# Edge-attribute product regrouped into 64×64 PE tiles with paired attribute loads, and more one-hot chunks in the first layer

A Trainium2 kernel in raw Bass, reviewed for correctness before it was run.

## The reference

~~~python
import numpy as np
import jax
import jax.numpy as jnp
def _softmax(x, axis=-1):
    return jax.nn.softmax(x, axis=axis)
def _gelu(x):
    return jax.nn.gelu(x, approximate=True)
def _silu(x):
    return jax.nn.silu(x)
def _sigmoid(x):
    return jax.nn.sigmoid(x)
def _layernorm(x, axis=-1, eps=1e-05):
    m = jnp.mean(x, axis=axis, keepdims=True)
    v = jnp.var(x, axis=axis, keepdims=True)
    return (x - m) / jnp.sqrt(v + eps)
def _scatter_add(tgt, idx, src, axis=0):
    return tgt.at[idx].add(src)
def _segment_sum(src, seg, n):
    return jax.ops.segment_sum(src, seg, n)
kernel_name = 'mk_gnn_resnorm_d1_gnn_r32_bbb970'
def setup_inputs(seed: int=0):
    np.random.seed(seed)
    _w = jnp.asarray
    def _rec_inputs():
        import jax
        import jax.numpy as jnp
        _gk = jax.random.key(seed)
        x = -0.000202 + 1 * jax.random.normal(jax.random.fold_in(_gk, 1), (3125, 64), jnp.float32)
        _s = jax.random.randint(jax.random.fold_in(_gk, 2), (50000,), 0, 3125, jnp.int32)
        _d = jax.random.randint(jax.random.fold_in(_gk, 3), (50000,), 0, 3125, jnp.int32)
        _loop = jnp.arange(3125, dtype=jnp.int32)
        src = jnp.concatenate([_s, _d, _loop])
        dst = jnp.concatenate([_d, _s, _loop])
        _o = jnp.argsort(dst, stable=True)
        src = src[_o]
        dst = dst[_o]
        edge_attr_64 = -5.16925e-05 + 1.00005 * jax.random.normal(jax.random.fold_in(_gk, 11), (103125, 64), jnp.float32)
        return (x, src, dst, edge_attr_64)
    x, src, dst, edge_attr_64 = _rec_inputs()
    def _L0_gnn_setup():
        import jax, jax.numpy as jnp
        import numpy as np
        N = 3125
        E = 50000
        C = 64
        H = 64
        L = 4
        EPS_MSG = 1e-07
        LN_EPS = 1e-05
        def _layernorm(x, g, b):
            mu = jnp.mean(x, axis=-1, keepdims=True)
            var = jnp.mean(jnp.square(x - mu), axis=-1, keepdims=True)
            return (x - mu) * jax.lax.rsqrt(var + LN_EPS) * g + b
        def _genconv(h, edge_attr, src, dst, w1, b1, g1, bb1, w2, b2, t):
            msg = jax.nn.relu(h[src] + edge_attr) + EPS_MSG
            m = msg * t
            seg_max = jax.lax.stop_gradient(jax.ops.segment_max(m, dst, num_segments=N))
            ex = jnp.exp(m - seg_max[dst])
            denom = jax.ops.segment_sum(ex, dst, num_segments=N)
            alpha = ex / (denom[dst] + 1e-16)
            agg = jax.ops.segment_sum(msg * alpha, dst, num_segments=N)
            out = h + agg
            z = jax.nn.relu(_layernorm(out @ w1 + b1, g1, bb1))
            return z @ w2 + b2
        key = jax.random.key(seed)
        ks = jax.random.split(key, 16)
        s = 0.05
        return {'x': jax.random.normal(ks[0], (N, C), jnp.float32), 'edge_index': jax.random.randint(ks[1], (2, E), 0, N, jnp.int32), 'edge_attr': jax.random.normal(ks[2], (E, C), jnp.float32), 'enc_node_w': jax.random.normal(ks[3], (C, H), jnp.float32) * s, 'enc_node_b': jnp.zeros((H,), jnp.float32), 'enc_edge_w': jax.random.normal(ks[4], (C, H), jnp.float32) * s, 'enc_edge_b': jnp.zeros((H,), jnp.float32), 'ln_g': jnp.ones((L, H), jnp.float32), 'ln_b': jnp.zeros((L, H), jnp.float32), 'mlp1_w': jax.random.normal(ks[5], (L, H, 2 * H), jnp.float32) * s, 'mlp1_b': jnp.zeros((L, 2 * H), jnp.float32), 'mlp_ln_g': jnp.ones((L, 2 * H), jnp.float32), 'mlp_ln_b': jnp.zeros((L, 2 * H), jnp.float32), 'mlp2_w': jax.random.normal(ks[6], (L, 2 * H, H), jnp.float32) * s, 'mlp2_b': jnp.zeros((L, H), jnp.float32), 't': jnp.ones((L,), jnp.float32)}
    _L0_gnn_all = _L0_gnn_setup()
    _L0_gnn_in = {k: v for k, v in _L0_gnn_all.items() if k in ('enc_node_w', 'enc_node_b', 'enc_edge_w', 'enc_edge_b', 'ln_g', 'ln_b', 'mlp1_w', 'mlp1_b', 'mlp_ln_g', 'mlp_ln_b', 'mlp2_w', 'mlp2_b', 't')}
    del _L0_gnn_all
    return {'x': x, 'src': src, 'dst': dst, 'edge_attr_64': edge_attr_64, 'L0_gnn_enc_node_w': _L0_gnn_in['enc_node_w'], 'L0_gnn_enc_node_b': _L0_gnn_in['enc_node_b'], 'L0_gnn_enc_edge_w': _L0_gnn_in['enc_edge_w'], 'L0_gnn_enc_edge_b': _L0_gnn_in['enc_edge_b'], 'L0_gnn_ln_g': _L0_gnn_in['ln_g'], 'L0_gnn_ln_b': _L0_gnn_in['ln_b'], 'L0_gnn_mlp1_w': _L0_gnn_in['mlp1_w'], 'L0_gnn_mlp1_b': _L0_gnn_in['mlp1_b'], 'L0_gnn_mlp_ln_g': _L0_gnn_in['mlp_ln_g'], 'L0_gnn_mlp_ln_b': _L0_gnn_in['mlp_ln_b'], 'L0_gnn_mlp2_w': _L0_gnn_in['mlp2_w'], 'L0_gnn_mlp2_b': _L0_gnn_in['mlp2_b'], 'L0_gnn_t': _L0_gnn_in['t']}
def reference(x, src, dst, edge_attr_64, L0_gnn_enc_node_w, L0_gnn_enc_node_b, L0_gnn_enc_edge_w, L0_gnn_enc_edge_b, L0_gnn_ln_g, L0_gnn_ln_b, L0_gnn_mlp1_w, L0_gnn_mlp1_b, L0_gnn_mlp_ln_g, L0_gnn_mlp_ln_b, L0_gnn_mlp2_w, L0_gnn_mlp2_b, L0_gnn_t):
    import jax
    import jax.numpy as jnp
    def _L0_gnn_ref(x, edge_index, edge_attr, enc_node_w, enc_node_b, enc_edge_w, enc_edge_b, ln_g, ln_b, mlp1_w, mlp1_b, mlp_ln_g, mlp_ln_b, mlp2_w, mlp2_b, t):
        import jax, jax.numpy as jnp
        import numpy as np
        N = 3125
        E = 50000
        C = 64
        H = 64
        L = 4
        EPS_MSG = 1e-07
        LN_EPS = 1e-05
        def _layernorm(x, g, b):
            mu = jnp.mean(x, axis=-1, keepdims=True)
            var = jnp.mean(jnp.square(x - mu), axis=-1, keepdims=True)
            return (x - mu) * jax.lax.rsqrt(var + LN_EPS) * g + b
        def _genconv(h, edge_attr, src, dst, w1, b1, g1, bb1, w2, b2, t):
            msg = jax.nn.relu(h[src] + edge_attr) + EPS_MSG
            m = msg * t
            seg_max = jax.lax.stop_gradient(jax.ops.segment_max(m, dst, num_segments=N))
            ex = jnp.exp(m - seg_max[dst])
            denom = jax.ops.segment_sum(ex, dst, num_segments=N)
            alpha = ex / (denom[dst] + 1e-16)
            agg = jax.ops.segment_sum(msg * alpha, dst, num_segments=N)
            out = h + agg
            z = jax.nn.relu(_layernorm(out @ w1 + b1, g1, bb1))
            return z @ w2 + b2
        src, dst = (edge_index[0], edge_index[1])
        h = x @ enc_node_w + enc_node_b
        e = edge_attr @ enc_edge_w + enc_edge_b
        h = _genconv(h, e, src, dst, mlp1_w[0], mlp1_b[0], mlp_ln_g[0], mlp_ln_b[0], mlp2_w[0], mlp2_b[0], t[0])
        for i in range(1, L):
            z = jax.nn.relu(_layernorm(h, ln_g[i], ln_b[i]))
            h = h + _genconv(z, e, src, dst, mlp1_w[i], mlp1_b[i], mlp_ln_g[i], mlp_ln_b[i], mlp2_w[i], mlp2_b[i], t[i])
        return jax.nn.relu(_layernorm(h, ln_g[0], ln_b[0]))
    edge_index = jnp.stack([src, dst])
    x = _layernorm(x + _L0_gnn_ref(x, edge_index, edge_attr_64, L0_gnn_enc_node_w, L0_gnn_enc_node_b, L0_gnn_enc_edge_w, L0_gnn_enc_edge_b, L0_gnn_ln_g, L0_gnn_ln_b, L0_gnn_mlp1_w, L0_gnn_mlp1_b, L0_gnn_mlp_ln_g, L0_gnn_mlp_ln_b, L0_gnn_mlp2_w, L0_gnn_mlp2_b, L0_gnn_t), axis=-1)
    return x
_drawn_inputs = setup_inputs
def setup_inputs(seed=0):
    import zlib
    import numpy as np
    out = dict(_drawn_inputs(seed))
    spreads = {'L0_gnn_enc_node_b': (0.0, 0.1),
     'L0_gnn_enc_edge_b': (0.0, 0.1),
     'L0_gnn_ln_g': (1.0, 0.2),
     'L0_gnn_ln_b': (0.0, 0.1),
     'L0_gnn_mlp1_b': (0.0, 0.1),
     'L0_gnn_mlp_ln_g': (1.0, 0.2),
     'L0_gnn_mlp_ln_b': (0.0, 0.1),
     'L0_gnn_mlp2_b': (0.0, 0.1),
     'L0_gnn_t': (1.0, 0.6)}
    factors = {}
    for name, (base, spread) in spreads.items():
        noise = np.random.default_rng([zlib.crc32(name.encode()), seed]).standard_normal(out[name].shape)
        drawn = base * np.exp(spread * noise) if base else spread * noise
        out[name] = jnp.asarray(drawn.astype(out[name].dtype))
    for name, factor in factors.items():
        out[name] = (out[name] * factor).astype(out[name].dtype)
    return out
~~~

## The kernel before

This version passed the check below.

Parts that the change does not touch are left out, as marked.

~~~python
import concourse.bass as bass
from concourse import mybir
from contextlib import ExitStack
P = 128
F = 64
HID = 128
LAYERS = 4
NODES = 3125
EDGES = 103125
NT = -(-NODES // P)
NP_ROWS = NT * P
HALVES = 2
CH = 1024
KT = CH // P
BANK = 512
SLOTS = 3
XS = 4
SQ = 32
NSQ = CH // SQ
FB = F // SQ
NSTORE = P // SQ
EA = -(-EDGES // HALVES)
EB = EDGES - EA
COLS = -(-EA // BANK) * BANK
NBLK = -(-COLS // CH)
TAIL = [512, 512, 256, 128, 128]
WIDTHS = [CH] * ((COLS - sum(TAIL)) // CH) + TAIL
STARTS = [sum(WIDTHS[:_c]) for _c in range(len(WIDTHS))]
NCH = len(WIDTHS)
ROWS = P // HALVES
RC = COLS // ROWS
SKIP = (COLS - EA) // P
BOUNDARY_ROW = NBLK * CH * HALVES
ZERO_ROW = BOUNDARY_ROW + 1
TABLE_ROWS = BOUNDARY_ROW + 2
EPS_MSG = 1e-7
LN_EPS = 1e-5
BIG = 1.5e38
FAR = 1 << 20
GROUPS = [(0, 3), (3, 4), (7, 4), (11, 4), (15, 4), (19, 4), (23, 2)]
NG = len(GROUPS)
TG = 4
H0_GROUPS = [(0, 7), (7, 7), (14, 7), (21, 4)]
KEY_SLOTS = 3
KEEP_CHUNKS = 2
KEEP_SLOTS = 2
NKEEP = -(-NCH // KEEP_CHUNKS)
GB = 5
PIECES_1H = NT // GB
SPLIT = 2
PARTS = [(0, SPLIT), (SPLIT, PIECES_1H)]
HOT_SLOTS = 2
BIT_SLOTS = 3
FIRST_CHOSEN = [c for c in range(NCH) if c % 2 == 0 and 4 <= c <= 48]
CHOSEN = [c for c in range(NCH) if c < 2 or (c % 2 == 0 or c % 8 == 5) and 4 <= c <= 48]
BUILD_SLOT = {0: 50, 1: 52}
BANKS = sorted(set(FIRST_CHOSEN + CHOSEN), key=lambda c: BUILD_SLOT.get(c, c))
BANK_SLOTS = [BUILD_SLOT.get(c, c) for c in BANKS]
NB1H = len(BANKS)
PART_SCALE = [2.0 ** 14, 2.0 ** 13, 2.0 ** 11, 2.0 ** 7, 2.0 ** -1]
BANK_COLS = HALVES * BANK
SUB = NB1H * BANK_COLS // P
assert ROWS * RC == COLS and sum(n for _, n in GROUPS) == NT and sum(n for _, n in H0_GROUPS) == NT
def width(c):
    return WIDTHS[c]
def tiles(c):
    return width(c) // P
def first_tile(c):
    return SKIP if c == 0 else 0
# ... lines 70 to 75 left out
def pieces_before(layer, c):
    past = len(FIRST_CHOSEN) + (layer - 1) * len(CHOSEN) if layer > 0 else 0
    return PIECES_1H * (past + sum(k < c for k in chosen(layer)))
def hot_slot(c):
    return CHOSEN.index(c) % HOT_SLOTS
def loads_before(layer, c):
    per_layer = sum(hot_slot(k) == hot_slot(c) for k in CHOSEN)
    return (layer - 1) * per_layer + CHOSEN.index(c) // HOT_SLOTS
def gathered_tiles(layer, c):
    return BANK // P if c in chosen(layer) else tiles(c)
def block_of(c):
    return STARTS[c] // CH, STARTS[c] % CH
def keep_chunks(b):
    return range(b * KEEP_CHUNKS, min((b + 1) * KEEP_CHUNKS, NCH))
GATHERS_UP_TO = []
for _g in range(LAYERS * NCH):
    _c = _g % NCH
    GATHERS_UP_TO.append((GATHERS_UP_TO[_g - SLOTS] if _g >= SLOTS else 0) + HALVES * (gathered_tiles(_g // NCH, _c) - first_tile(_c)))
assert sum(WIDTHS) == COLS and NCH % SLOTS == 0 and NCH % 2 == 0 and NT % GB == 0 and SUB * P == NB1H * BANK_COLS
assert all(tiles(c) == KT for c in BANKS) and min(BANK_SLOTS) >= 4 and SKIP < BANK // P
def gnn_kernel(nc, x_nodes, x_t, dst_stream, src_tiles, src_banks, attr_t, enc_node_w, enc_node_b, enc_edge_w, enc_edge_b,
               ln_g, ln_b, mlp1, mlp_ln_g, mlp_ln_b, mlp2_w, mlp2_b, t_in,
# ... lines 98 to 100 left out
    ALU, ACT, AX = mybir.AluOpType, mybir.ActivationFunctionType, mybir.AxisListType
# ... lines 102 to 106 left out
    with ExitStack() as ctx:
        def sb(name, shape, dt=f32):
            return ctx.enter_context(nc.sbuf_tensor(name, shape, dt))
        def slots(name, n, shape, dt=f32):
            return [sb(f"{name}{s}", shape, dt) for s in range(n)]
        def sem(name):
            return ctx.enter_context(nc.semaphore(name))
        def sems(name, n):
            return [sem(f"{name}{s}") for s in range(n)]
        ident = sb("ident", [P, P])
        ones = sb("ones", [P, P])
        eps_col = sb("eps_col", [P, 1])
        enc_edge2 = sb("enc_edge2", [P, P])
        edge_bias = sb("edge_bias", [P, 1])
        enc_node = sb("enc_node", [F + 1, F])
        w1 = sb("w1", [F + 1, LAYERS, HID])
        w2 = sb("w2", [HID, LAYERS, F])
        b2 = sb("b2", [P, LAYERS, F])
        w1_mean = sb("w1_mean", [F + 1, LAYERS])
        w2_mean = sb("w2_mean", [HID, LAYERS])
        b2_mean = sb("b2_mean", [P, LAYERS])
        g1c = sb("g1c", [HID, LAYERS])
        b1c = sb("b1c", [HID, LAYERS])
        lng = sb("lng", [P, LAYERS, F])
        lnb = sb("lnb", [P, LAYERS, F])
        tcol = sb("tcol", [P, LAYERS])
        keep8 = slots("keep", KEEP_SLOTS, [P, KEEP_CHUNKS * CH], u8)
        one_hot = sb("one_hot", [P, PIECES_1H, GB, BANK_COLS], fp8)
        z_parts = sb("z_parts", [P, NT, 3, F], bf16)
        scale_of = sb("scale_of", [P, NT])
        bit_value = sb("bit_value", [P, GB])
        lane_off = sb("lane_off", [P, 1])
        idx = sb("idx", [P, NBLK * KT * HALVES], i32)
        attr = slots("attr", SLOTS, [P, CH])
        gath = slots("gath", SLOTS, [P, KT * HALVES * F])
        msg = slots("msg", SLOTS, [P, CH])
        decay = slots("decay", SLOTS, [P, CH])
        top = slots("top", 2, [P, 1])
        state_all = sb("state_all", [P, 2, 2, CH])
        state = [state_all[:, s] for s in range(2)]
        rows_all = sb("rows_all", [P, 2, NSQ, 2, SQ])
        rows = [rows_all[:, s] for s in range(2)]
        below = state_all[:, :, :, :].rearrange("p a b c -> p (a b c)")[:, 0:NT * P].rearrange("p (t r) -> p t r", r=P)
# ... lines 150 to 160 left out
        BW = BANK_COLS // 4
        HOT_WORDS = PIECES_1H * GB * BANK_COLS // 4
        N_SHARED, N_AGG, N_BITS = 4 * TG * HID + 4 * TG * F, NT * 2 * F, (PIECES_1H + 1) * BW
# ... lines 164 to 166 left out
        hot = [one_hot, between[:, 0:HOT_WORDS].bitcast(fp8).rearrange("p (i k c) -> p i k c", i=PIECES_1H, k=GB)]
        def carve(at, n, inner):
            return shared[:, at:at + TG * inner * n].rearrange("p (s t e) -> p s t e", s=n, e=inner)
        hid_all, nb_all = carve(0, 2, HID), carve(4 * TG * HID, 2, F)
        hid, nb = [hid_all[:, s] for s in range(2)], [nb_all[:, s] for s in range(2)]
        hidT = [shared[:, (2 + s) * TG * HID:(3 + s) * TG * HID] for s in range(2)]
        z_rest = shared[:, 0:NT * F].rearrange("p (t f) -> p t f", f=F)
        bits_now = [shared[:, 0:N_BITS], between[:, N_SHARED + N_AGG:N_SHARED + N_AGG + N_BITS], sb("bits_third", [P, N_BITS])[:, :]]
        bits_words = [b.bitcast(i32) for b in bits_now]
        lane_bytes = [b[:, PIECES_1H * BW:(PIECES_1H + 1) * BW].bitcast(u8) for b in bits_now]
        lane_bits = [shared[:, (PIECES_1H + 1) * BW:(PIECES_1H + 1 + GB) * BW].bitcast(i32),
                     x_sb[:, :, :].rearrange("p t f -> p (t f)")[:, 0:GB * BW].bitcast(i32)]
        lane_miss = shared[:, (PIECES_1H + 1 + GB) * BW:(PIECES_1H + 2 + GB) * BW].bitcast(u8)
        node_in = slots("node_in", 2, [P, TG, F])
        inT = slots("inT", 2, [F + 1, TG * P])
        sq1 = [gath[1][:, s * TG * HID:(s + 1) * TG * HID].rearrange("p (t e) -> p t e", e=HID) for s in range(2)]
        sq2 = slots("sq2", 2, [P, TG, F])
        sq3 = [attr[2][:, s * TG * F:(s + 1) * TG * F].rearrange("p (t f) -> p t f", f=F) for s in range(2)]
        zn = slots("zn", 2, [P, TG, F])
        yn = [attr[s][:, 0:TG * F].rearrange("p (t f) -> p t f", f=F) for s in range(2)]
        var1, sd1, rstd1 = (slots(n, 2, [P, TG]) for n in ("var1", "sd1", "rstd1"))
        var2, sd2, rstd2 = (slots(n, 2, [P, TG]) for n in ("var2", "sd2", "rstd2"))
        var3, sd3, rstd3, mean3 = (slots(n, 2, [P, TG]) for n in ("var3", "sd3", "rstd3", "mean3"))
        agg_parts = agg.rearrange("p t (f q j) -> p t f q j", q=2, j=SQ)
        agg_flat = between[:, N_SHARED:N_SHARED + N_AGG]
        keys = agg_flat[:, 0:RC]
        key_rows = [agg_flat[:, (1 + i) % KEY_SLOTS * RC:((1 + i) % KEY_SLOTS + 1) * RC] for i in range(KEY_SLOTS)]
# ... lines 194 to 222 left out
        X = [ctx.enter_context(nc.psum_tensor(f"X{s}", [P, CH], f32)) for s in range(XS)]
# ... lines 224 to 233 left out
        pool_set, ident_set, zero_stored = sem("pool_set"), sem("ident_set"), sem("zero_stored")
        keep_ready, keep_stored, keep_landed = sem("keep_ready"), sem("keep_stored"), sems("keep_landed", KEEP_SLOTS)
        banks_landed, bits_steps, bits_ready, bits_stored = sem("banks_landed"), sem("bits_steps"), sem("bits_ready"), sem("bits_stored")
        bits_landed, off_lane, spread, built = sems("bits_landed", BIT_SLOTS), sem("off_lane"), sem("spread"), sem("built")
        used, hot_stored, hot_landed = sem("used"), sems("hot_stored", len(PARTS)), [sems(f"hot_landed{s}_", len(PARTS)) for s in range(HOT_SLOTS)]
        split_steps, z_split, attr_used = sem("split_steps"), sem("z_split"), sem("attr_used")
        keys_stored, prep = sem("keys_stored"), sem("prep")
        diag_ready, bounds_ready, h0_ready, h0_copied = sem("diag_ready"), sem("bounds_ready"), sem("h0_ready"), sem("h0_copied")
        rows_found, keys_gathered = sem("rows_found"), sems("keys_gathered", KEY_SLOTS)
        keys_counted, counted_under, pos_ready = sem("keys_counted"), sem("counted_under"), sem("pos_ready")
        centred, weights_ready = sem("centred"), sem("weights_ready")
        z_shifted, z_ready, z_stored = sem("z_shifted"), sem("z_ready"), sem("z_stored")
        attr_landed, gathered, stored = sems("attr_landed", SLOTS), sems("gathered", SLOTS), sems("stored", 2)
        x_ready, msg_ready, tm_ready, pen_ready = sem("x_ready"), sem("msg_ready"), sem("tm_ready"), sem("pen_ready")
        first_max, run_max, last_max, shifted = sem("first_max"), sem("run_max"), sem("last_max"), sem("shifted")
        above_ready, exp_ready, below_ready, decay_ready = sem("above_ready"), sem("exp_ready"), sem("below_ready"), sem("decay_ready")
        weighted, den_ready, num_ready = sem("weighted"), sem("den_ready"), sem("num_ready")
        den_turned, rows_ready = sem("den_turned"), sem("rows_ready")
        ends_t, ends_shifted, ends_exped, ends_step = sem("ends_t"), sem("ends_shifted"), sem("ends_exped"), sem("ends_step")
        ends_ready, ends_stored = sem("ends_ready"), sem("ends_stored")
        agg_gathered = sems("agg_gathered", NG)
        nb_ready = sem("nb_ready")
        node_step, in_ready, in_t, in_copied = sem("node_step"), sem("in_ready"), sem("in_t"), sem("in_copied")
# ... lines 257 to 262 left out
        N_X, N_DST, N_CONST, N_PARAM = 3, 6, 3, 7
        PREP_CHUNKS = range(1, 1 + NT)
        @block.sync
        def _(sp):
            sp.dma_start(enc_node[0:F, :], enc_node_w).then_inc(x_landed, 16)
            sp.dma_start(enc_node[F:F + 1, :], enc_node_b).then_inc(x_landed, 16)
            sp.dma_start(xT[0:F, :], x_t).then_inc(x_landed, 16)
            for h in range(HALVES):
                sp.dma_start(dnow[h * ROWS:(h + 1) * ROWS, :], dst_now[h]).then_inc(dst_landed, 16)
                sp.dma_start(dbef[h * ROWS:(h + 1) * ROWS, :], dst_before[h]).then_inc(dst_landed, 16)
                sp.dma_start(last_i[:, h:h + 1], dst_stream[h:h + 1, COLS:COLS + 1].broadcast_to([P, 1])).then_inc(dst_landed, 16)
            sp.dma_start(idx[:, :], src_tiles).then_inc(idx_landed, 16)
            sp.wait_ge(consts_set, 1)
            for h in range(HALVES):
                sp.dma_start(enc_edge2[h * F:(h + 1) * F, h * F:(h + 1) * F], enc_edge_w).then_inc(consts_landed, 16)
            sp.dma_start(edge_bias[:, :], enc_edge_b).then_inc(consts_landed, 16)
            def load_attr(g):
                if g >= SLOTS:
                    sp.wait_ge(attr_used, g - SLOTS + 1)
                c = g % NCH
                blk, at = block_of(c)
                sp.dma_start(attr[g % SLOTS][:, 0:width(c)], attr_t[blk * P:(blk + 1) * P, at:at + width(c)])\
                    .then_inc(attr_landed[g % SLOTS], 16)
            def load_keep(k):
                layer, b = k // NKEEP, k % NKEEP
                if k >= KEEP_SLOTS:
                    layer_was, b_was = (k - KEEP_SLOTS) // NKEEP, (k - KEEP_SLOTS) % NKEEP
                    sp.wait_ge(pen_ready, layer_was * NCH + keep_chunks(b_was)[-1] + 1)
                at = STARTS[keep_chunks(b)[0]]
                n = sum(width(c) for c in keep_chunks(b))
                for h in range(HALVES):
                    sp.dma_start(keep8[k % KEEP_SLOTS][h * F:(h + 1) * F, 0:n],
                                 keep_stream[h][:, at:at + n].broadcast_to([F, n])).then_inc(keep_landed[k % KEEP_SLOTS], 16)
            def store_rows(layer, c, parts):
                g = layer * NCH + c
                blk, at = block_of(c)
# ... lines 299 to 301 left out
                for a in parts:
                    sp.dma_start(rows_by_chunk[blk, a, :, b0:b0 + n, :],
                                 rows[g % 2][a * SQ:(a + 1) * SQ, 0:n].rearrange("i b q j -> i b (q j)")).then_inc(stored[g % 2], 16)
            def load_bits(n):
                if n == 0:
                    sp.wait_ge(bits_stored, 16)
                    sp.wait_ge(z_split, 1)
                if n >= BIT_SLOTS:
                    sp.wait_ge(built, (n - BIT_SLOTS + 1) * PIECES_1H)
                sp.dma_start(bits_now[n % BIT_SLOTS].bitcast(u8).rearrange("p (r c) -> p r c", c=BANK_COLS),
                             bits_dram[:, n * BANK_COLS:(n + 1) * BANK_COLS].unsqueeze(0)
                             .broadcast_to([P, PIECES_1H + 1, BANK_COLS])).then_inc(bits_landed[n % BIT_SLOTS], 16)
            def store_part(n, part):
                a, b = PARTS[part]
                sp.wait_ge(built, n * PIECES_1H + b)
                sp.dma_start(one_hot_dram[n * P:(n + 1) * P, a:b], one_hot[:, a:b]).then_inc(hot_stored[part], 16)
            load_attr(0)
            sp.wait_ge(consts_set, 4)
            sp.wait_ge(keep_ready, 1)
            for h in range(HALVES):
                sp.dma_start(keep_stream[h][:, 0:COLS].rearrange("o (r c) -> (o r) c", c=RC),
                             keepc[h * ROWS:(h + 1) * ROWS, :]).then_inc(keep_stored, 16)
            for i, (t, n) in enumerate(H0_GROUPS):
                sp.wait_ge(h0_copied, i + 1)
                sp.dma_start(z_rows[:, t:t + n, :], z_sb[:, t:t + n, :]).then_inc(z_stored, 16)
            sp.wait_ge(keep_stored, 16 * HALVES)
            load_keep(0)
            sp.dma_start(tcol[:, :], t_in.broadcast_to([P, LAYERS])).then_inc(t_landed, 16)
            sp.wait_ge(keep_ready, 2)
            sp.dma_start(keys_dram, keys).then_inc(keys_stored, 16)
            load_attr(1)
            load_attr(2)
            for k in range(1, KEEP_SLOTS):
                load_keep(k)
            sp.wait_ge(rows_found, 1)
            sp.dma_start(src_i, src_banks).then_inc(banks_landed, 16)
            sp.wait_ge(bits_ready, 1)
            sp.dma_start(bits_dram.rearrange("r (q c) -> q r c", c=SUB), bits).then_inc(bits_stored, 16)
            load_bits(0)
            for n in range(1, BIT_SLOTS):
                load_bits(n)
            sp.dma_start(w1[:, :, :], mlp1).then_inc(params_landed, 16)
            sp.dma_start(w2[:, :, :], mlp2_w).then_inc(params_landed, 16)
            sp.dma_start(b2[:, :, :], mlp2_b.broadcast_to([P, LAYERS, F])).then_inc(params_landed, 16)
            sp.dma_start(g1c[:, :], mlp_ln_g).then_inc(params_landed, 16)
            sp.dma_start(b1c[:, :], mlp_ln_b).then_inc(params_landed, 16)
            sp.dma_start(lng[:, :, :], ln_g.broadcast_to([P, LAYERS, F])).then_inc(params_landed, 16)
            sp.dma_start(lnb[:, :, :], ln_b.broadcast_to([P, LAYERS, F])).then_inc(params_landed, 16)
            sp.dma_start(rows_table[ZERO_ROW:ZERO_ROW + 1, :], zero_row[:, :]).then_inc(zero_stored, 16)
            loaded = 3
            for layer in range(LAYERS):
                for c in range(NCH):
                    g = layer * NCH + c
                    if c % KEEP_CHUNKS == 0 and c < NCH - KEEP_CHUNKS and layer * NKEEP + c // KEEP_CHUNKS >= 1:
                        load_keep(layer * NKEEP + c // KEEP_CHUNKS + KEEP_SLOTS - 1)
                    while loaded <= min(g + SLOTS + 2, (layer + 1) * NCH + SLOTS - 1, LAYERS * NCH - 1):
                        load_attr(loaded)
                        loaded += 1
                    if layer == 0:
                        for part in (1, 0):
                            n = bank_built_for(c + 2 + (part == 0))
                            if n is not None:
                                store_part(n, part)
                        n = bank_built_for(c + 2)
                        if n is not None and n + BIT_SLOTS < NB1H:
                            load_bits(n + BIT_SLOTS)
                    if layer == LAYERS - 1 and c == 0:
                        sp.wait_ge(built, NB1H * PIECES_1H)
                        sp.dma_start(x_sb[:, :, :], x_nodes).then_inc(nodes_landed, 16)
# ... lines 371 to 389 left out
        def _(pool):
# ... lines 391 to 400 left out
            def gather_keys(i):
                if i == 0:
                    pool.wait_ge(rows_found, 1)
                    pool.wait_ge(keys_stored, 16)
                if i >= KEY_SLOTS:
# ... lines 406 to 410 left out
            for layer in range(LAYERS):
# ... lines 412 to 416 left out
                for c in range(NCH):
                    g = layer * NCH + c
                    s = g % SLOTS
                    if g >= SLOTS:
                        pool.wait_ge(x_ready, g - SLOTS + 1)
                    settle()
                    for n in range(first_tile(c) * HALVES, gathered_tiles(layer, c) * HALVES):
                        col = STARTS[c] // P * HALVES + n
                        pool.indirect_dma_start(out=gath[s][:, n * F:(n + 1) * F], out_offset=None, in_=z_table,
                                                in_offset=bass.IndirectOffsetOnAxis(ap=idx[:, col:col + 1], axis=0))\
                            .then_inc(gathered[s], 16)
                    if layer == 0 and c in PREP_CHUNKS:
                        gather_keys(c - PREP_CHUNKS[0])
                pool.wait_ge(stored[0], 16 * NSTORE * ((layer + 1) * NCH // 2 + ((layer + 1) * NCH) % 2))
                pool.wait_ge(stored[1], 16 * NSTORE * ((layer + 1) * NCH // 2))
                pool.wait_ge(ends_stored, 16 * (layer + 1))
                if layer == 0:
# ... lines 434 to 442 left out
        def _(pe):
            pe.wait_ge(x_landed, 16 * N_X)
            pe.wait_ge(consts_set, 3)
            for i, (t0, n) in enumerate(H0_GROUPS):
                for t in range(t0, t0 + n):
                    last = nc.tensor.matmul(h0_bank[i][:, (t - t0) * F:(t - t0 + 1) * F], xT[:, t * P:(t + 1) * P],
                                            enc_node[:, :], start=True, stop=True)
                last.then_inc(h0_ready, 1)
            pe.wait_ge(diag_ready, 1)
            nc.tensor.matmul(conv_bank[0][:, 0:P], ones[:, :], diag[:, :], start=True, stop=True).then_inc(bounds_ready, 1)
            pe.wait_ge(consts_landed, 16 * N_CONST)
            pe.wait_ge(pool_set, 2)
            pe.wait_ge(h0_copied, len(H0_GROUPS))
            def edge_product(layer, c):
                g = layer * NCH + c
                s = g % SLOTS
                pe.wait_ge(attr_landed[s], 16 * (g // SLOTS + 1))
                if g >= XS:
                    pe.wait_ge(num_ready, g - XS + 1)
                for b in range(0, width(c), BANK):
                    last = nc.tensor.matmul(X[g % XS][:, b:b + BANK], enc_edge2[:, :], attr[s][:, b:b + BANK],
                                            start=True, stop=False)
                last.then_inc(attr_used, 1)
            def add_by_one_hot(layer, c, part):
                x = X[(layer * NCH + c) % XS]
                if part == 0 and c == chosen(layer)[0]:
                    pe.wait_ge(z_split, layer + 1)
                if layer == 0:
                    bank = one_hot
                else:
                    bank = hot[hot_slot(c)]
                    pe.wait_ge(hot_landed[hot_slot(c)][part], 16 * (loads_before(layer, c) + 1))
                for i in range(*PARTS[part]):
                    if layer == 0:
                        pe.wait_ge(built, bank_of(c) * PIECES_1H + i + 1)
                    for k in range(GB):
                        for third in range(3):
                            for h in range(HALVES):
                                last = nc.tensor.matmul(x[h * F:(h + 1) * F, BANK:CH], z_parts[:, i * GB + k, third, :],
                                                        bank[:, i, k, h * BANK:(h + 1) * BANK], start=False,
                                                        stop=(i * GB + k == NT - 1 and third == 2))
                    last.then_inc(used, 1)
            def add_rows(layer, c):
                g = layer * NCH + c
                s = g % SLOTS
                pe.wait_ge(gathered[s], 16 * GATHERS_UP_TO[g])
                for k in range(gathered_tiles(layer, c)):
                    last = nc.tensor.matmul(X[g % XS][:, k * P:(k + 1) * P], gath[s][:, k * P:(k + 1) * P], ident[:, :],
                                            is_transpose=True, start=False,
                                            stop=((k + 1) * P % BANK == 0 or k + 1 == tiles(c)))
                last.then_inc(x_ready, 1)
            def turn_z(q, i, n):
                if q >= 2:
                    pe.wait_ge(in_copied, q - 1)
                for k in range(n):
                    nc.tensor.matmul(in_bank[q % 2][0:F, k * P:(k + 1) * P], z_sb[:, GROUPS[i][0] + k, :], ident[:, :],
                                     is_transpose=True, start=k == 0, stop=False)
            def turn_in(q, n):
                pe.wait_ge(in_ready, q + 1)
                for k in range(n):
                    last = nc.tensor.matmul(in_bank[q % 2][0:F, k * P:(k + 1) * P], node_in[q % 2][:, k, :], ident[:, :],
                                            is_transpose=True, start=False, stop=k == n - 1)
                last.then_inc(in_t, 1)
            def hidden(q, i, n, layer):
                pe.wait_ge(in_copied, q + 1)
                for k in range(n):
                    last = nc.tensor.matmul(hid_bank[q % 2][:, k * HID:(k + 1) * HID], inT[q % 2][:, k * P:(k + 1) * P],
                                            w1[:, layer, :], start=True, stop=True)
                last.then_inc(hidden_ready, 1)
            def turn_hid(q, i, n):
                pe.wait_ge(hid_ready, q + 1)
                for k in range(n):
                    last = nc.tensor.transpose(turn_bank[q % 2][:, k * P:(k + 1) * P], hid[q % 2][:, k, :], ident[:, :])
                last.then_inc(hid_t, 1)
            def convolve(q, i, n, layer):
                pe.wait_ge(hid_copied, q + 1)
                for k in range(n):
                    last = nc.tensor.matmul(conv_bank[q % 2][:, k * F:(k + 1) * F], hidT[q % 2][:, k * P:(k + 1) * P],
                                            w2[:, layer, :], start=True, stop=True)
                last.then_inc(conv_ready, 1)
            for layer in range(LAYERS):
                if layer > 0:
                    pe.wait_ge(h_added, layer * NG)
                edge_product(layer, 0)
                edge_product(layer, 1)
# ... lines 528 to 543 left out
                w = width(NCH - 1)
                pe.wait_ge(last_max, g + 1)
                pe.wait_ge(num_ready, g - XS + 2)
                nc.tensor.matmul(ends_at(layer)[:, 0:P], top[g % 2][:, :], ident[:, :], start=True, stop=True).then_inc(ends_t, 1)
                pe.wait_ge(num_ready, g + 1)
                for n in range(2):
                    last = nc.tensor.matmul(ends_at(layer)[:, (n + 1) * P:(n + 2) * P], state[g % 2][:, n, w - 1:w], ident[:, :],
                                            start=True, stop=True)
                last.then_inc(ends_t, 1)
                pe.wait_ge(ends_ready, layer + 1)
                if layer == 0:
                    pe.wait_ge(weights_ready, 1)
                turn_z(layer * NG, 0, GROUPS[0][1])
                for i in range(NG + 1):
# ... lines 558 to 569 left out
        def _(act):
            def penalties(layer, c):
# ... lines 572 to 574 left out
                k, at = layer * NKEEP + c // KEEP_CHUNKS, STARTS[c] - STARTS[c - c % KEEP_CHUNKS]
                act.wait_ge(keep_landed[k % KEEP_SLOTS], 16 * HALVES * (k // KEEP_SLOTS + 1))
                if g >= SLOTS:
                    act.wait_ge(num_ready, g - SLOTS + 1)
                nc.scalar.activation(decay[s][:, 0:w], keep8[k % KEEP_SLOTS][:, at:at + w], ACT.Copy,
                                     scale=BIG, bias=-BIG).then_inc(pen_ready, 1)
            def messages(layer, c):
# ... lines 582 to 585 left out
                if g >= SLOTS:
                    act.wait_ge(weighted, g - SLOTS + 1)
                nc.scalar.activation(msg[s][:, 0:w], X[g % XS][:, 0:w], ACT.Relu, bias=edge_bias[:, :]).then_inc(msg_ready, 1)
                act.wait_ge(msg_ready, g + 1)
                nc.scalar.activation(X[g % XS][:, 0:w], msg[s][:, 0:w], ACT.Copy, scale=tcol[:, layer:layer + 1])\
# ... lines 591 to 616 left out
            def count_keys(i):
                if i == 0:
                    act.wait_ge(rows_found, 1)
                act.wait_ge(keys_gathered[i % KEY_SLOTS], 16 * (i // KEY_SLOTS + 1))
                if i > 0:
# ... lines 622 to 627 left out
            def load_part(layer, j, part):
# ... lines 629 to 631 left out
                if j >= HOT_SLOTS:
                    act.wait_ge(used, pieces_before(layer, CHOSEN[j - HOT_SLOTS]) + b)
                else:
                    act.wait_ge(used, pieces_before(layer, 0))
# ... lines 636 to 649 left out
            def square_hidden(q, n):
                act.wait_ge(hidden_ready, q + 1)
                for k in range(n):
                    last = nc.scalar.activation(sq1[q % 2][:, k, :], hid_bank[q % 2][:, k * HID:(k + 1) * HID], ACT.Square,
                                                accum_out=var1[q % 2][:, k:k + 1])
                last.then_inc(var1_ready, 1)
            def square_h(q, t, n):
                act.wait_ge(h_added, q + 1)
                for k in range(n):
                    last = nc.scalar.activation(sq2[q % 2][:, k, :], h_sb[:, t + k, :], ACT.Square, accum_out=var2[q % 2][:, k:k + 1])
                last.then_inc(var2_ready, 1)
            def deviation(count, ready, var, sd, n, scale, done):
                act.wait_ge(ready, count)
# ... lines 663 to 670 left out
            def square_y(i, n):
                act.wait_ge(y_ready, i + 1)
                for k in range(n):
                    last = nc.scalar.activation(sq3[i % 2][:, k, :], yn[i % 2][:, k, :], ACT.Square, accum_out=var3[i % 2][:, k:k + 1])
                last.then_inc(var3_ready, 1)
            def write_out(i, t, n):
                act.wait_ge(rstd3_ready, i + 1)
                for k in range(n):
                    last = nc.scalar.activation(x_sb[:, t + k, :], yn[i % 2][:, k, :], ACT.Copy, scale=rstd3[i % 2][:, k:k + 1])
                last.then_inc(fin_ready, 1)
            for i, (t, n) in enumerate(H0_GROUPS):
                act.wait_ge(h0_ready, i + 1)
                nc.scalar.activation(z_sb[:, t:t + n, :], h0_bank[i][:, 0:n * F].rearrange("p (t f) -> p t f", f=F), ACT.Copy)\
                    .then_inc(h0_copied, 1)
            act.wait_ge(consts_landed, 16 * N_CONST)
            act.wait_ge(consts_set, 5)
            for layer in range(LAYERS):
# ... lines 688 to 725 left out
                for a in range(NSTORE // 2, NSTORE):
                    act.dma_start(rows_by_chunk[blk, a, :, b0:b0 + n, :],
                                  rows[g % 2][a * SQ:(a + 1) * SQ, 0:n].rearrange("i b q j -> i b (q j)")).then_inc(stored[g % 2], 16)
                nc.scalar.activation(sd3[0][:, 0:1], eps_col[:, :], ACT.Sqrt)
                if layer == 0:
# ... lines 731 to 758 left out
        def _(dve):
            v = nc.vector
            class Steps:
# ... lines 762 to 768 left out
                def link(self, ins):
                    self.mark(ins)
                    self.wait()
            v.memset(enc_edge2[:, :], 0.0).then_inc(consts_set, 1)
            v.memset(ones[:, :], 1.0).then_inc(consts_set, 1)
            v.memset(xT[F:F + 1, :], 1.0).then_inc(consts_set, 1)
# ... lines 775 to 812 left out
            p.link(v.tensor_scalar(row_f[:, :], row_f[:, :], float(ROWS - 1), None, ALU.add))
            v.tensor_copy(row_i[:, :], row_f[:, :]).then_inc(rows_found, 1)
            def turn_state(layer, c, q, done):
                g = layer * NCH + c
# ... lines 817 to 849 left out
            def numerator_sums(layer, c):
# ... lines 851 to 853 left out
                if g >= 2:
                    dve.wait_ge(stored[g % 2], 16 * NSTORE * (g // 2))
                turn_state(layer, c, 0, den_turned)
                dve.wait_ge(weighted, g + 1)
# ... lines 858 to 922 left out
            def find_positions():
                dve.wait_ge(keys_counted, NT)
                dve.wait_ge(rows_found, 1)
                p.link(v.tensor_tensor(cnt_eq[:, :], cnt_le[:, :], cnt_eq[:, :], ALU.subtract))
                p.mark(v.tensor_scalar(cnt_eq[:, :], cnt_eq[:, :], 1.0, None, ALU.min))
# ... lines 928 to 1057 left out
def kernel(x, src, dst, edge_attr_64, L0_gnn_enc_node_w, L0_gnn_enc_node_b, L0_gnn_enc_edge_w, L0_gnn_enc_edge_b,
# ... lines 1059 to 1067 left out
    x_pad[:NODES] = x
    def streams(a, front):
        s = np.zeros((HALVES, front + COLS) + a.shape[1:], a.dtype)
        s[0, front + COLS - EA:] = a[:EA]
        s[1, front + COLS - EB:] = a[EA:][::-1]
        return s
    def chunked(a):
        s = np.zeros((HALVES, NBLK * CH) + a.shape[2:], a.dtype)
        s[:, :COLS] = a
        return s.reshape((HALVES, NBLK) + ((CH,) if a.ndim > 2 else (KT, P)) + a.shape[2:])
    dst_s = streams(dst, 1)
    dst_s[0, :1 + COLS - EA] = -1
    dst_s[1, :1 + COLS - EB] = FAR
    dst_s[0, 0], dst_s[1, 0] = -2, 2 * FAR
    src_s = chunked(streams(src, 0)).transpose(3, 1, 2, 0).reshape(P, NBLK * KT * HALVES)
    src_b = np.stack([streams(src, 0)[:, c * CH + BANK:(c + 1) * CH] for c in BANKS]).reshape(P, SUB)
    attr_s = chunked(streams(attr, 0)).transpose(1, 0, 3, 2).reshape(NBLK * P, CH)
    nxt = list(range(1, LAYERS)) + [0]
    mlp1 = np.concatenate([arr(L0_gnn_mlp1_w), arr(L0_gnn_mlp1_b)[:, None, :]], axis=1)
    arrays = {
        "x_nodes": x_pad.reshape(NT, P, F).transpose(1, 0, 2),
        "x_t": x_pad.T,
        "dst_stream": dst_s,
        "src_tiles": src_s,
        "src_banks": src_b,
        "attr_t": attr_s,
        "enc_node_w": arr(L0_gnn_enc_node_w),
        "enc_node_b": arr(L0_gnn_enc_node_b).reshape(1, F),
        "enc_edge_w": arr(L0_gnn_enc_edge_w),
        "enc_edge_b": np.concatenate([arr(L0_gnn_enc_edge_b)] * HALVES).reshape(P, 1),
# ... lines 1098 to 1108 left out
    args = [nc.dram_tensor(k, a.shape, mybir.dt.from_np(a.dtype), kind="ExternalInput").ap() for k, a in arrays.items()]
    f32 = mybir.dt.float32
    args.append(nc.dram_tensor("z_table", (NP_ROWS, F), f32).ap())
    args.append(nc.dram_tensor("rows_table", (TABLE_ROWS, 2 * F), f32).ap())
    args.append(nc.dram_tensor("keep_dram", (HALVES, COLS), mybir.dt.uint8).ap())
    args.append(nc.dram_tensor("keys_dram", (P, RC), f32).ap())
    args.append(nc.dram_tensor("bits_dram", (PIECES_1H + 1, NB1H * BANK_COLS), mybir.dt.uint8).ap())
    args.append(nc.dram_tensor("one_hot_dram", (NB1H * P, PIECES_1H, GB, BANK_COLS), mybir.dt.float8e5).ap())
    args.append(nc.dram_tensor("y_out", (NODES, F), f32, kind="ExternalOutput").ap())
# ... lines 1118 to 1121 left out
~~~

## The change

The edge encoder's product no longer uses a 128×128 block-diagonal weight that is half zeros. The host lays each chunk out so that its two 512-column banks sit on partitions 0–63 and 64–127, and four K=64, M=64 matmuls, one per bank and stream half, fill the four quarters of the PE array. Attribute loads then move two chunks per DMA into two double-width slots, and the keep loads are issued one chunk earlier. The PE time saved goes to two more one-hot chunks (17 and 33) and to using the odd one-hot chunks from 5 on in layer 0 as well.

~~~diff
--- before.py
+++ after.py
@@ -49,11 +49,13 @@
 PIECES_1H = NT // GB
 SPLIT = 2
 PARTS = [(0, SPLIT), (SPLIT, PIECES_1H)]
 HOT_SLOTS = 2
+PAIR_SLOTS = 2
+PAIRS = NCH // 2
 BIT_SLOTS = 3
-FIRST_CHOSEN = [c for c in range(NCH) if c % 2 == 0 and 4 <= c <= 48]
-CHOSEN = [c for c in range(NCH) if c < 2 or (c % 2 == 0 or c % 8 == 5) and 4 <= c <= 48]
+FIRST_CHOSEN = [c for c in range(NCH) if (c % 2 == 0 or c % 8 == 5 or c in (17, 33)) and 4 <= c <= 48]
+CHOSEN = [c for c in range(NCH) if c < 2 or (c % 2 == 0 or c % 8 == 5 or c in (17, 33)) and 4 <= c <= 48]
 BUILD_SLOT = {0: 50, 1: 52}
 BANKS = sorted(set(FIRST_CHOSEN + CHOSEN), key=lambda c: BUILD_SLOT.get(c, c))
 BANK_SLOTS = [BUILD_SLOT.get(c, c) for c in BANKS]
 NB1H = len(BANKS)
@@ -84,8 +86,14 @@
 def gathered_tiles(layer, c):
     return BANK // P if c in chosen(layer) else tiles(c)
 def block_of(c):
     return STARTS[c] // CH, STARTS[c] % CH
+def attr_cols(c):
+    return HALVES * min(width(c), BANK)
+def attr_at(c):
+    return attr_cols(c - 1) if c % 2 else 0
+def attr_parts(c):
+    return P if width(c) == CH else F
 def keep_chunks(b):
     return range(b * KEEP_CHUNKS, min((b + 1) * KEEP_CHUNKS, NCH))
 GATHERS_UP_TO = []
 for _g in range(LAYERS * NCH):
@@ -115,9 +123,9 @@
             return [sem(f"{name}{s}") for s in range(n)]
         ident = sb("ident", [P, P])
         ones = sb("ones", [P, P])
         eps_col = sb("eps_col", [P, 1])
-        enc_edge2 = sb("enc_edge2", [P, P])
+        enc_edge2 = sb("enc_edge2", [P, F])
         edge_bias = sb("edge_bias", [P, 1])
         enc_node = sb("enc_node", [F + 1, F])
         w1 = sb("w1", [F + 1, LAYERS, HID])
         w2 = sb("w2", [HID, LAYERS, F])
@@ -136,9 +144,9 @@
         scale_of = sb("scale_of", [P, NT])
         bit_value = sb("bit_value", [P, GB])
         lane_off = sb("lane_off", [P, 1])
         idx = sb("idx", [P, NBLK * KT * HALVES], i32)
-        attr = slots("attr", SLOTS, [P, CH])
+        attr = slots("attr", PAIR_SLOTS, [P, 2 * CH])
         gath = slots("gath", SLOTS, [P, KT * HALVES * F])
         msg = slots("msg", SLOTS, [P, CH])
         decay = slots("decay", SLOTS, [P, CH])
         top = slots("top", 2, [P, 1])
@@ -180,9 +188,9 @@
         node_in = slots("node_in", 2, [P, TG, F])
         inT = slots("inT", 2, [F + 1, TG * P])
         sq1 = [gath[1][:, s * TG * HID:(s + 1) * TG * HID].rearrange("p (t e) -> p t e", e=HID) for s in range(2)]
         sq2 = slots("sq2", 2, [P, TG, F])
-        sq3 = [attr[2][:, s * TG * F:(s + 1) * TG * F].rearrange("p (t f) -> p t f", f=F) for s in range(2)]
+        sq3 = [attr[s][:, CH:CH + TG * F].rearrange("p (t f) -> p t f", f=F) for s in range(2)]
         zn = slots("zn", 2, [P, TG, F])
         yn = [attr[s][:, 0:TG * F].rearrange("p (t f) -> p t f", f=F) for s in range(2)]
         var1, sd1, rstd1 = (slots(n, 2, [P, TG]) for n in ("var1", "sd1", "rstd1"))
         var2, sd2, rstd2 = (slots(n, 2, [P, TG]) for n in ("var2", "sd2", "rstd2"))
@@ -242,9 +250,9 @@
         rows_found, keys_gathered = sem("rows_found"), sems("keys_gathered", KEY_SLOTS)
         keys_counted, counted_under, pos_ready = sem("keys_counted"), sem("counted_under"), sem("pos_ready")
         centred, weights_ready = sem("centred"), sem("weights_ready")
         z_shifted, z_ready, z_stored = sem("z_shifted"), sem("z_ready"), sem("z_stored")
-        attr_landed, gathered, stored = sems("attr_landed", SLOTS), sems("gathered", SLOTS), sems("stored", 2)
+        attr_landed, gathered, stored = sems("attr_landed", PAIR_SLOTS), sems("gathered", SLOTS), sems("stored", 2)
         x_ready, msg_ready, tm_ready, pen_ready = sem("x_ready"), sem("msg_ready"), sem("tm_ready"), sem("pen_ready")
         first_max, run_max, last_max, shifted = sem("first_max"), sem("run_max"), sem("last_max"), sem("shifted")
         above_ready, exp_ready, below_ready, decay_ready = sem("above_ready"), sem("exp_ready"), sem("below_ready"), sem("decay_ready")
         weighted, den_ready, num_ready = sem("weighted"), sem("den_ready"), sem("num_ready")
@@ -273,17 +281,17 @@
                 sp.dma_start(last_i[:, h:h + 1], dst_stream[h:h + 1, COLS:COLS + 1].broadcast_to([P, 1])).then_inc(dst_landed, 16)
             sp.dma_start(idx[:, :], src_tiles).then_inc(idx_landed, 16)
             sp.wait_ge(consts_set, 1)
             for h in range(HALVES):
-                sp.dma_start(enc_edge2[h * F:(h + 1) * F, h * F:(h + 1) * F], enc_edge_w).then_inc(consts_landed, 16)
+                sp.dma_start(enc_edge2[h * F:(h + 1) * F, :], enc_edge_w).then_inc(consts_landed, 16)
             sp.dma_start(edge_bias[:, :], enc_edge_b).then_inc(consts_landed, 16)
-            def load_attr(g):
-                if g >= SLOTS:
-                    sp.wait_ge(attr_used, g - SLOTS + 1)
-                c = g % NCH
-                blk, at = block_of(c)
-                sp.dma_start(attr[g % SLOTS][:, 0:width(c)], attr_t[blk * P:(blk + 1) * P, at:at + width(c)])\
-                    .then_inc(attr_landed[g % SLOTS], 16)
+            def load_attr_pair(k):
+                if k >= PAIR_SLOTS:
+                    sp.wait_ge(attr_used, 2 * (k - PAIR_SLOTS + 1))
+                c = k % PAIRS * 2
+                parts, n = attr_parts(c), attr_at(c + 1) + attr_cols(c + 1)
+                sp.dma_start(attr[k % PAIR_SLOTS][0:parts, 0:n], attr_t[k % PAIRS * P:k % PAIRS * P + parts, 0:n])\
+                    .then_inc(attr_landed[k % PAIR_SLOTS], 16)
             def load_keep(k):
                 layer, b = k // NKEEP, k % NKEEP
                 if k >= KEEP_SLOTS:
                     layer_was, b_was = (k - KEEP_SLOTS) // NKEEP, (k - KEEP_SLOTS) % NKEEP
@@ -314,9 +322,9 @@
             def store_part(n, part):
                 a, b = PARTS[part]
                 sp.wait_ge(built, n * PIECES_1H + b)
                 sp.dma_start(one_hot_dram[n * P:(n + 1) * P, a:b], one_hot[:, a:b]).then_inc(hot_stored[part], 16)
-            load_attr(0)
+            load_attr_pair(0)
             sp.wait_ge(consts_set, 4)
             sp.wait_ge(keep_ready, 1)
             for h in range(HALVES):
                 sp.dma_start(keep_stream[h][:, 0:COLS].rearrange("o (r c) -> (o r) c", c=RC),
@@ -328,10 +336,9 @@
             load_keep(0)
             sp.dma_start(tcol[:, :], t_in.broadcast_to([P, LAYERS])).then_inc(t_landed, 16)
             sp.wait_ge(keep_ready, 2)
             sp.dma_start(keys_dram, keys).then_inc(keys_stored, 16)
-            load_attr(1)
-            load_attr(2)
+            load_attr_pair(1)
             for k in range(1, KEEP_SLOTS):
                 load_keep(k)
             sp.wait_ge(rows_found, 1)
             sp.dma_start(src_i, src_banks).then_inc(banks_landed, 16)
@@ -347,16 +354,18 @@
             sp.dma_start(b1c[:, :], mlp_ln_b).then_inc(params_landed, 16)
             sp.dma_start(lng[:, :, :], ln_g.broadcast_to([P, LAYERS, F])).then_inc(params_landed, 16)
             sp.dma_start(lnb[:, :, :], ln_b.broadcast_to([P, LAYERS, F])).then_inc(params_landed, 16)
             sp.dma_start(rows_table[ZERO_ROW:ZERO_ROW + 1, :], zero_row[:, :]).then_inc(zero_stored, 16)
-            loaded = 3
+            loaded = PAIR_SLOTS
             for layer in range(LAYERS):
                 for c in range(NCH):
                     g = layer * NCH + c
-                    if c % KEEP_CHUNKS == 0 and c < NCH - KEEP_CHUNKS and layer * NKEEP + c // KEEP_CHUNKS >= 1:
-                        load_keep(layer * NKEEP + c // KEEP_CHUNKS + KEEP_SLOTS - 1)
-                    while loaded <= min(g + SLOTS + 2, (layer + 1) * NCH + SLOTS - 1, LAYERS * NCH - 1):
-                        load_attr(loaded)
+                    if c == 0 and layer > 0:
+                        load_keep(layer * NKEEP + KEEP_SLOTS - 1)
+                    if (c + 1) % KEEP_CHUNKS == 0 and c + 1 < NCH - KEEP_CHUNKS:
+                        load_keep(layer * NKEEP + (c + 1) // KEEP_CHUNKS + KEEP_SLOTS - 1)
+                    while loaded <= min((g + 5) // 2, (layer + 1) * PAIRS + PAIR_SLOTS - 1, LAYERS * PAIRS - 1):
+                        load_attr_pair(loaded)
                         loaded += 1
                     if layer == 0:
                         for part in (1, 0):
                             n = bank_built_for(c + 2 + (part == 0))
@@ -454,15 +463,20 @@
             pe.wait_ge(pool_set, 2)
             pe.wait_ge(h0_copied, len(H0_GROUPS))
             def edge_product(layer, c):
                 g = layer * NCH + c
-                s = g % SLOTS
-                pe.wait_ge(attr_landed[s], 16 * (g // SLOTS + 1))
+                k = g // 2
+                s, at = k % PAIR_SLOTS, attr_at(c)
+                pe.wait_ge(attr_landed[s], 16 * (k // PAIR_SLOTS + 1))
                 if g >= XS:
                     pe.wait_ge(num_ready, g - XS + 1)
-                for b in range(0, width(c), BANK):
-                    last = nc.tensor.matmul(X[g % XS][:, b:b + BANK], enc_edge2[:, :], attr[s][:, b:b + BANK],
-                                            start=True, stop=False)
+                elif g == XS - 1:
+                    pe.wait_ge(rows_found, 1)
+                w = min(width(c), BANK)
+                for b in range(-(-width(c) // BANK)):
+                    for h in range(HALVES):
+                        last = nc.tensor.matmul(X[g % XS][h * F:(h + 1) * F, b * BANK:b * BANK + w], enc_edge2[b * F:(b + 1) * F, :],
+                                                attr[s][b * F:(b + 1) * F, at + h * w:at + (h + 1) * w], start=True, stop=False)
                 last.then_inc(attr_used, 1)
             def add_by_one_hot(layer, c, part):
                 x = X[(layer * NCH + c) % XS]
                 if part == 0 and c == chosen(layer)[0]:
@@ -1080,9 +1094,16 @@
     dst_s[1, :1 + COLS - EB] = FAR
     dst_s[0, 0], dst_s[1, 0] = -2, 2 * FAR
     src_s = chunked(streams(src, 0)).transpose(3, 1, 2, 0).reshape(P, NBLK * KT * HALVES)
     src_b = np.stack([streams(src, 0)[:, c * CH + BANK:(c + 1) * CH] for c in BANKS]).reshape(P, SUB)
-    attr_s = chunked(streams(attr, 0)).transpose(1, 0, 3, 2).reshape(NBLK * P, CH)
+    attr_h = streams(attr, 0)
+    attr_s = np.zeros((PAIRS * P, 2 * CH), attr.dtype)
+    for c in range(NCH):
+        row, at, w = c // 2 * P, attr_at(c), min(width(c), BANK)
+        for b in range(attr_parts(c) // F):
+            for h in range(HALVES):
+                attr_s[row + b * F:row + (b + 1) * F, at + h * w:at + (h + 1) * w] = \
+                    attr_h[h, STARTS[c] + b * BANK:STARTS[c] + b * BANK + w].T
     nxt = list(range(1, LAYERS)) + [0]
     mlp1 = np.concatenate([arr(L0_gnn_mlp1_w), arr(L0_gnn_mlp1_b)[:, None, :]], axis=1)
     arrays = {
         "x_nodes": x_pad.reshape(NT, P, F).transpose(1, 0, 2),
~~~

## The check

The check is the build for the chip, then a run in the instruction-level simulator with its race detector on. The run must end, and the outputs must be finite and agree with the reference within bounds. The ways it can end:

A. it passes
B. a data race: two accesses to the same memory (SBUF, PSUM or DRAM) that nothing orders, a PSUM bank conflict among them
C. a semaphore race: a wait that different increments can meet, or an increment or clear that is not ordered with a wait and can change what the wait sees
D. deadlock or hang: instructions wait on each other for ever, whether the build finds the cycle, the simulator stops, or the run times out
E. NaN or inf turns up in an output or on the way
F. wrong values: finite, but they differ from the reference by more than the check allows
G. a read of memory that was never written or still holds another tile's data, or an access out of bounds
H. the build refuses the kernel: no space, an operand or instruction that the hardware rules do not allow, or a check of the builder such as low-precision accumulation
I. the chip stops the program with an error

## The review, before the run

Sizes: COLS = 51712, NCH = 54 (49 chunks of 1024, then 512, 512, 256, 128, 128), PAIRS = 27.

**Attribute layout.** The host writes `attr_s[row + b*F..., at + h*w...]`. The matmul reads `attr[s][b*F:(b+1)*F, at + h*w:...]` and writes half h, bank b.
- A full pair fills 2048 columns.
- Pair 24 (1024 + 512) loads 128 partitions and 2048 columns.
- Pairs 25 and 26 load 64 partitions, with 1024+512 and 256+256 columns.
- Narrow chunks read only partitions 0–63, so nothing unloaded is read. X is written on both halves over exactly the width that `messages` reads.

**PE and PSUM.** Row tile b writes bank b only, so two row tiles never share a bank and quadrant. The two halves of one bank are separate column tiles in different quadrants. By the Trainium skill's PSUM page, a `start=True` clears only the bank × quadrants it writes, so h=1 does not clear h=0. Weights, moving data and output start at partition 0 or 64. Both `enc_edge2` halves are fully loaded; N_CONST stays 3.

**attr slots.** `edge_product` adds one to `attr_used` per chunk, on its last matmul. `load_attr_pair(k)` waits for 2(k−1), which covers every chunk of pair k−2, the slot's last user. `attr_landed[k % 2]` has one load in flight, because the next load needs both consumers of the previous one. NCH is even, so g//2 gives the right pair across layers.

**SP order and deadlock.** At odd g the newest pair waits for `attr_used` ≥ g+3, as the old load of g+5 did; at even g it waits for less. At g = 51 pair 28 waits for 54, as before. The keep loads cover the same blocks: 1 at c=0 in later layers, then 2 to 26 at c=1 to 49. Each of blocks 2 to 26 waits for `pen_ready` of chunk c one iteration earlier. That penalty needs `num_ready` of chunk c−3, and the attribute wait in the same iteration already needs c−2.

**Lost implied order.** Chunk 3's load used to follow `sp.wait_ge(rows_found, 1)`, which kept PE out of X[3] until DVE had used the bounds product. Pair 1 now loads earlier, and `elif g == XS - 1: pe.wait_ge(rows_found, 1)` restores that order. Chunk 1 also arrives earlier, so X[1] is written sooner. PE has already waited for all of `h0_copied`, so the only danger would be some other setup use of X[1] in the left-out bank aliases. The explicit wait only on X[3] suggests the bounds bank lies there.

**Scratch aliases.** `sq3` moves to columns 1024–1279 of attr[0] and attr[1], while `yn` keeps 0–255, so they are disjoint. Both belong to the final output, after every last-layer product, and no load passes LAYERS*PAIRS−1.

**One-hot chunks.** BANKS grows from 31 to 33 and CHOSEN likewise; `hot_slot` and `loads_before` are computed from CHOSEN, so the pattern holds. FIRST_CHOSEN grows from 23 to 31. `pieces_before`, GATHERS_UP_TO and the DRAM sizes follow by formula. Building slot 5 already waited for use of bank 4; building 6 after 5 has the same shape one step later. Stores of the preceding bank are issued at least one iteration ahead, so no cycle appears. The two-slot reuse spacing in later layers remains at least two chunks.

**Space.** attr grows from 12 to 16 KiB per partition. Adding up the visible tensors gives roughly 204 KB against about 213 KB usable, with some small tensors unseen. SUB grows from 248 to 264, and the views holding `src_i` and `bits` are not shown.

**Numerics.** The dropped terms were products with zeros. The extra one-hot chunks use the existing three-part split.

The least trusted place is the left-out carving: SBUF space, SUB-sized scratch, and what shares X[1] during setup.

Chances: A 75, B 7, C 1, D 5, E 1, F 3, G 1, H 6, I 1.

Forecast: A

## The result

The version passed the check.

## An earlier try

An earlier version of this change failed with a data race:

~~~text
PsumBankConflict: PSUM bank conflict (core 0): PE WRITE(X3) and the earlier DVE READ(X3) both use PSUM bank 6, partitions 0-31, and nothing orders them: the earlier instruction is DVE instruction #35 and engine PE is only synchronized with DVE instructions through #23. Two engines may not access one 2048-byte PSUM bank within the same 32-partition quadrant at the same time, reads included and whether or not their bytes overlap (here partitions 0-127 on DVE and 0-63 on PE): the bank is one single-ported RAM per partition and the hardware does not arbitrate. On trn2 the NEFF runs to completion and NRT reports TRAINIUM_NC_ERROR_TYPE_PSUM_COLLISION (NRT_EXEC_COMPLETED_WITH_ERR, code 1004), a colliding read can return corrupted data and a colliding Activation or DVE write is mostly dropped; measured for every pairing of a PE write, an Activation read or write and a DVE read or write in one block, clean across quadrants and across banks. Order the two with a semaphore wait, or put them on different banks. (neuron-cc's scheduler fences such pairs, in a pass concourse does not run; Tile serializes the accesses to each PSUM bank.)
[cut]
~~~

From that version to this one:

~~~diff
--- before.py
+++ after.py
@@ -463,18 +463,20 @@
             pe.wait_ge(pool_set, 2)
             pe.wait_ge(h0_copied, len(H0_GROUPS))
             def edge_product(layer, c):
                 g = layer * NCH + c
                 k = g // 2
                 s, at = k % PAIR_SLOTS, attr_at(c)
                 pe.wait_ge(attr_landed[s], 16 * (k // PAIR_SLOTS + 1))
                 if g >= XS:
                     pe.wait_ge(num_ready, g - XS + 1)
+                elif g == XS - 1:
+                    pe.wait_ge(rows_found, 1)
                 w = min(width(c), BANK)
                 for b in range(-(-width(c) // BANK)):
                     for h in range(HALVES):
                         last = nc.tensor.matmul(X[g % XS][h * F:(h + 1) * F, b * BANK:b * BANK + w], enc_edge2[b * F:(b + 1) * F, :],
                                                 attr[s][b * F:(b + 1) * F, at + h * w:at + (h + 1) * w], start=True, stop=False)
                 last.then_inc(attr_used, 1)
             def add_by_one_hot(layer, c, part):
                 x = X[(layer * NCH + c) % XS]
                 if part == 0 and c == chosen(layer)[0]:
~~~

## Which parts matter

Each of these was run through the same check:

- the change without its part at lines 184 to 246 (from `sq3 = [attr[2][:, s * TG * F:(s + 1) * TG * F].rearrange("p (t f) -> p`) of the kernel before: was refused by the build ("IndexError: list index out of range /   line 1139, in kernel: gnn_kernel(nc, *args) /   line 192, in gnn_kernel: sq3 = [attr[2][:, s * TG * F:(s + 1) * TG * F].rearrange("p (t f) -> p t f", f=F) for s in range(2)]")

## Why

**X[3] in the setup phase.** This was the riskiest place, and the earlier try decides it. Without the new wait, the check stopped on a PE write of X3 and an earlier DVE read of X3 in bank 6, with PE synchronized only through DVE instruction #23 while the read was #35. The only difference to the passing version is `elif g == XS - 1:` with `pe.wait_ge(rows_found, 1)`.

The old kernel had this order indirectly, through the load of chunk 3. It issued `load_attr(1)` and `load_attr(2)`, then `sp.wait_ge(rows_found, 1)`, and loaded chunk 3 only inside the loop. PE could not write X[3] before that load landed, so DVE had already passed `rows_found`. Now chunk 3 travels with chunk 2 in `load_attr_pair(1)`, ahead of that SP wait. Chunks with g >= XS are held by `num_ready`, and chunk 3 is the only chunk on X[3] below that.

The new wait closes no cycle. PE issues the product that raises `bounds_ready` before its first `edge_product`, and the run ended. The DVE read is probably that of the bounds product in `conv_bank[0]`; this is inferred, because the alias of that bank is left out.

**X[1].** Chunk 1 also arrives earlier, with pair 0. PE has waited for `h0_copied` in full before any `edge_product`. The race detector found nothing on X[1] in the passing run.

**Four small matmuls per full chunk.** Row tile b writes only bank b, through `X[g % XS][h * F:(h + 1) * F, b * BANK:b * BANK + w]`. The halves h write different quadrants, so the second `start=True` does not clear the first half's bits. Two row tiles that write one bank and quadrant at the same time can collide on a chip, by the Trainium skill's PSUM page (not run).

**Attribute slots.** `attr_used` rises once per chunk, so a pair raises it by 2. `sp.wait_ge(attr_used, 2 * (k - PAIR_SLOTS + 1))` makes pair 2 wait for 2, which is both chunks of pair 0. Without the factor 2, pair 2 would wait for 1 and could overwrite chunk 1's columns before PE read them (not run). `attr_landed` has one load in flight per slot, so 16 per load is unambiguous.

**Layout.** Host and kernel use the same `attr_at`, `w`, b and h. Pair 24 holds 1024 columns for chunk 48 and 1024 for chunk 49, which is 512 wide. Narrow chunks read partitions 0–63 only. The values matched the reference.

**Scratch views.** With two slots, `attr[2]` is gone. Leaving the part with `sq3` at its old text was refused with "IndexError: list index out of range". That run shows only that the view had to move. That the new place is free follows from the columns, 1024–1279 for `sq3` against 0–255 for `yn`, and from the clean run.

**One-hot chunks.** FIRST_CHOSEN grows from 23 to 31 entries and CHOSEN and BANKS from 31 to 33. The waits are computed from these lists. The run ended without a hang, and the build found the space.

**Not settled.** No run isolates the earlier keep loads, the larger FIRST_CHOSEN or the two added chunks. The free SBUF and the gain in time are not shown.

## On a chip

The pass does not show how a chip runs 64×64 tiles concurrently and then full-height matmuls into the same banks. `last.then_inc(attr_used, 1)` marks only the last of the four such matmuls of a full chunk (two in a narrow one); the Trainium skill's page on TensorE reports that concurrent matmuls complete in program order, which supports a single increment on the last. No chip run of this kernel is shown.

## The review in hindsight

The forecast was right, and the step that mattered is "Lost implied order". The review saw that chunk 3's load "used to follow `sp.wait_ge(rows_found, 1)`" and that pairing moved it ahead of that wait. It then tied the new `elif` to exactly that gap. The earlier try confirms the reading, since without those two lines the check reports a conflict between PE and DVE on X3.

It asked the same question of X[1], which also lost order, and left it as a doubt because the bank aliases are left out. That was fair, and the clean run answers it.

The slot counts were worked with numbers: 2(k−1) against one increment per chunk, and pair 28 waiting for 54. The one-hot paragraph is thinner. Its clause "building 6 after 5 has the same shape one step later" is an argument by likeness rather than a count, although much of the code it concerns is left out.

## What to carry to other kernels

When loads are merged or moved earlier, list every wait the old load stood behind. An engine that waited only for the load may have relied on those waits to stay off a PSUM bank, as PE did here on X[3]. If the order is lost, put it back as a direct wait on the engine that needs it. When a slot starts to hold several units but its semaphore still counts one per unit, multiply the reuse wait to match.
